# A change to a kernel

A Trainium2 kernel in raw Bass. Each change is traced through the code before it is run; then its result is given, and at the end why.

## The inputs

From the reference program:

~~~python
kernel_name = 'mk_hybrid_d1_jaxref_r8_91c56b'
~~~

The reference program's inputs, by name, type and shape:

~~~text
L0_attn_a_x: float32 [16, 256, 128]
L0_attn_a_W_attn: float32 [128, 384]
L0_attn_a_W_proj: float32 [128, 128]
L0_attn_b_W_in: float32 [128, 512]
L0_attn_b_conv_w: float32 [4, 1, 256]
L0_attn_b_conv_b: float32 [256]
L0_attn_b_W_x: float32 [256, 96]
L0_attn_b_W_dt: float32 [64, 256]
L0_attn_b_b_dt: float32 [256]
L0_attn_b_A_log: float32 [256, 16]
L0_attn_b_D: float32 [256]
L0_attn_b_W_out: float32 [256, 128]
L0_ffn_w_freq_real: float32 [128, 128]
L0_ffn_w_freq_imag: float32 [128, 128]
L0_ffn_bias: float32 [128]
~~~

## The kernel

This version passes the check below. Parts that the changes do not touch are left out, as marked.

~~~python
from contextlib import ExitStack
import numpy as np
import concourse.bass as bass
from concourse import mybir
F32 = mybir.dt.float32
BF16 = mybir.dt.bfloat16
ALU = mybir.AluOpType
ACT = mybir.ActivationFunctionType
AX = mybir.AxisListType
P = 128
B, T, C = 16, 256, 128
TT = T // P
NH, HS, NL = 16, 8, 64
NP = NH // 2
POOLED = T // NL
NITER = 6
ZC = NL + HS
VC = HS + 1
DI, DT = 256, 2
NS, RK, KC = 16, 64, 4
NQ = 2
NU = NS // NQ
SLOTS = 17
UNIT_AT = {0: 0, 1: 1, 3: 2, 4: 3, 6: 4, 7: 5, 9: 6, 10: 7}
DVE_LINKS = (14, 6, 7, 6)
ACT_LINKS = (1, 1, 3, 1)
EPS = 1e-5
YS = 1.75 ** 0.5
LN_MOST = 2.0 ** 62
TAB = {}
_at = 0
for _name, _n in (("ident", P), ("halfsum", P), ("cos", P), ("sin", P), ("nsin", P), ("icos", P),
                  ("insin", P), ("headmask", 4), ("part1", 1), ("part2", 1), ("eps", 1), ("one", 1)):
    TAB[_name] = (_at, _at + _n)
    _at += _n
TABW = _at
def shape_tables():
    tab = np.zeros((P, TABW), np.float32)
    p = np.arange(P)
    angle = 2 * np.pi * (np.outer(p, p) % C) / C
    def put(name, a):
        tab[:, TAB[name][0]:TAB[name][1]] = a
    put("ident", np.eye(P))
    put("halfsum", (p[:, None] // NL == p[None, :] // NL) / YS)
    put("cos", np.cos(angle))
    put("sin", np.sin(angle))
    put("nsin", -np.sin(angle))
    put("icos", np.cos(angle) / C)
    put("insin", -np.sin(angle) / C)
    put("headmask", (p[:, None] // HS % 4 == np.arange(4)[None, :]) / POOLED)
    put("part1", -(p[:, None] // NS >= 1).astype(np.float32))
    put("part2", -(p[:, None] // NS >= 2).astype(np.float32))
    put("eps", EPS)
    put("one", 1.0)
    pick = np.zeros((3 * NS, NS, P), np.float32)
    for r in range(3 * NS):
# ... lines 57 to 59 left out
    def __init__(self, sem, per_batch):
        self.sem, self.per_batch = sem, per_batch
    def start(self, b):
        self.base, self.n = b * self.per_batch, 0
    def __call__(self, eng, ins):
        self.n += 1
        ins.then_inc(self.sem, 1)
        eng.wait_ge(self.sem, self.base + self.n)
def hybrid_layer_kernel(nc, x, W_attn, W_proj, W_in, conv_w, conv_b, W_x, W_dt, b_dt, A_log, D, W_out,
                        w_re, w_im, bias, tab, pick, out):
    ctx = ExitStack()
    with ctx:
        def sb(name, shape, dt=F32):
            return ctx.enter_context(nc.sbuf_tensor(name, shape, dt))
        def sem(name):
            return ctx.enter_context(nc.semaphore(name))
# ... lines 76 to 95 left out
        bias_b = sb("bias_b", [P, C])
        def const(name):
            return tb[:, TAB[name][0]:TAB[name][1]]
        ident = const("ident")
        xin = sb("xin", [P, TT, C])
        a_xn = sb("a_xn", [P, TT, C])
        a_xT = sb("a_xT", [P, T])
        qkT = sb("qkT", [P, 2, T])
        v1 = sb("v1", [P, TT, NH, VC])
        lm = sb("lm", [P, 2, NL])
        qz = sb("qz", [P, 4, NL])
        kz = sb("kz", [P, 4, NL])
        klu = sb("klu", [P, NL])
        nmaxL = sb("nmaxL", [P, 2 * TT * 4])
        EL = sb("EL", [P, 2, TT, 4 * NL])
        nmaxN = sb("nmaxN", [P, NP])
        EN = sb("EN", [P, 4, T])
        ENT = sb("ENT", [P, TT, NP, P])
        nmaxK = sb("nmaxK", [P, NP])
        Kw = sb("Kw", [P, NP, ZC])
        sumK = sb("sumK", [P, NP])
# ... lines 117 to 120 left out
        ELT = sb("ELT", [P, TT, NP, P])
        Yz = sb("Yz", [P, NP, ZC])
# ... lines 123 to 165 left out
        st = [sb(f"st{n}", [P, TT, 6]) for n in range(4)]
        mv = [sb(f"mv{n}", [P, TT, 2]) for n in range(4)]
        rs = [sb(f"rs{n}", [P, 4, TT]) for n in range(4)]
        PS = ctx.enter_context(nc.psum_tensor("PS", [P, 8, 512], F32))
        names = """weights_in tables_in x_in xres_in x_out
            pick_cast expA negA_ready convw_ready wx3_ready filled zeros_ready fT_ps fT_sb ffnM_ps ffnM_sb
            a_xn_ready a_xT_ps a_xT_ready v_ps v_ready qk_ps qk_ready lm_ready
            K_ps K_sub K_exp K_ready N_ps N_max N_exp NT_ps NT_act NT_dve nv_ps w_ready
            cs_ps Y0_ps YZ_ready L_ps L_sub L_exp LT_ps LT_act LT_dve
            heads_go sq_ps A_ready M_ready H_ready cube_ps zp_ready
            y_ps y_ready yT_ps yT_ready proj_ps x1_ready x1b_ready f_xn_ready f_xT_ps f_xT_ready f_ps x2_ready
            m_xn_ready m_xT_ps m_xT_ready conv_ps conv_out res_ps res_out gate_exp gate_cut gate_ready u_ready
            dlr_ps dlr_ready bc_ps bc_hi bc_ready dt_ps abs_read max_ready sp_ready delta_ready du_ready uD_ready sres_ready x2b_ready
            b_ps c_ps c_ready dA_ready dBu_ready h_ready hc_ready hs_ready y_acc ym_ready out_ps x3_ready x3b_ready
            g_xn_ready g_xT_ps g_xT_ready g_ps x4_ready""".split()
        S = {n: sem(n) for n in names}
# ... lines 182 to 185 left out
        NW = 15
        block = ctx.enter_context(nc.Block())
        def pipeline(eng, *stages):
            def turn_of_loop(i, lowest, highest):
                for slot in range(SLOTS):
                    for n, stage in stages:
                        if lowest <= n <= highest:
                            stage(i - n, slot)
            for i in range(3):
                turn_of_loop(i, 0, i)
            with eng.Fori(3, B) as i:
                turn_of_loop(i, 0, 3)
            for i in range(B, B + 3):
                turn_of_loop(i, i - B + 1, 3)
        def pairs(bank):
            return PS[:, bank:bank + 2, :].rearrange("p e (q m) -> p (e q) m", m=P)
        @block.sync
        def _(sp):
            def tokens(ap, b):
                return ap[bass.ds(b, 1), :, :].rearrange("b (t p) c -> p (b t) c", p=P)
            def load_x(b):
                sp.dma_start(xin[:, :, :], tokens(x, b)).then_inc(S["x_in"], 16)
            def load_residual(b):
                sp.dma_start(xres[:, :, :], tokens(x, b)).then_inc(S["xres_in"], 16)
            def store(b):
                sp.wait_ge(S["x4_ready"], b + 1)
                sp.dma_start(tokens(out, b), x4[:, :, :]).then_inc(S["x_out"], 16)
            sp.dma_start(tb[:, :], tab).then_inc(S["tables_in"], 16)
            load_x(0)
            sp.dma_start(wqkv[:, :], W_attn).then_inc(S["weights_in"], 16)
            sp.dma_start(wproj[:, :], W_proj).then_inc(S["weights_in"], 16)
            sp.dma_start(wre[:, :], w_re).then_inc(S["weights_in"], 16)
            sp.dma_start(wim[:, :], w_im).then_inc(S["weights_in"], 16)
            sp.dma_start(win[:, :], W_in).then_inc(S["weights_in"], 16)
            sp.dma_start(convw_b[:, :, :], conv_w.rearrange("k a d -> a k d").broadcast_to([P, KC, DI])
                         ).then_inc(S["weights_in"], 16)
            sp.dma_start(convb[:, :], conv_b.rearrange("(t p) -> p t", p=P),
                         allow_slow_non_contiguous=True).then_inc(S["weights_in"], 16)
            sp.dma_start(wx[:, :, :], W_x.rearrange("(t p) r -> p t r", p=P)).then_inc(S["weights_in"], 16)
            sp.dma_start(wdt[:, :], W_dt).then_inc(S["weights_in"], 16)
            sp.dma_start(bdt[:, :], b_dt.rearrange("(t p) -> p t", p=P),
                         allow_slow_non_contiguous=True).then_inc(S["weights_in"], 16)
            sp.dma_start(negA[:, :, :], A_log.rearrange("(t p) n -> p t n", p=P)).then_inc(S["weights_in"], 16)
            sp.dma_start(dskip[:, :], D.rearrange("(t p) -> p t", p=P),
                         allow_slow_non_contiguous=True).then_inc(S["weights_in"], 16)
            sp.dma_start(wout[:, :, :], W_out.rearrange("(t p) c -> p t c", p=P)).then_inc(S["weights_in"], 16)
            sp.dma_start(bias_b[:, :], bias.rearrange("(a c) -> a c", a=1).broadcast_to([P, C])
                         ).then_inc(S["weights_in"], 16)
            sp.dma_start(pick_f[:, :], pick).then_inc(S["weights_in"], 16)
            def turn_of_loop(i, with_store):
                if not isinstance(i, int) or i < B + 1:
                    if not isinstance(i, int) or i > 1:
                        sp.wait_ge(S["x1_ready"], i - 1)
                    if not isinstance(i, int) or i > 3:
                        sp.wait_ge(S["x_out"], 16 * (i - 3))
                    if not isinstance(i, int) or i > 0:
                        load_residual(i - 1)
                if not isinstance(i, int) or i < B - 1:
                    sp.wait_ge(S["a_xn_ready"], i + 1)
                    load_x(i + 1)
                if with_store:
                    store(i - 3)
            for i in range(4):
                turn_of_loop(i, i == 3)
            with sp.Fori(4, B - 1) as i:
                turn_of_loop(i, True)
            for i in range(B - 1, B + 3):
                turn_of_loop(i, True)
            sp.wait_ge(S["x_out"], 16 * B)
        @block.tensor
        def _(pe):
# ... lines 257 to 272 left out
            def turn(src, bank, done):
                for t in range(TT):
                    mm = pe.transpose(bank[:, t * P:(t + 1) * P], src[:, t, :], ident)
                mm.then_inc(done, 1)
            def project(xT, w, bank, done):
                for t in range(TT):
                    mm = pe.matmul(bank[:, t * C:(t + 1) * C], xT[:, t * P:(t + 1) * P], w,
                                   start=True, stop=True)
                mm.then_inc(done, 1)
            def by_head(bank, lhs, rhs, c0, done):
                order = [(s, 4 * s + p) for p in range(4) for s in range(2)]
                order += [(1 - s, 4 * s + p) for p in range(4) for s in range(2)]
                pe.sem_inc(S["heads_go"], 1)
                for s, q in order:
                    h = slice(s * NL, (s + 1) * NL)
                    mm = pe.matmul(pairs(bank)[h, q, c0:ZC], lhs[h, q, 0:NL], rhs[h, q, c0:ZC],
                                   start=True, stop=True)
                mm.then_inc(done, 1)
            def softmaxes(b, slot):
                if slot == 1:
                    pe.wait_ge(S["a_xn_ready"], b + 1)
                    turn(a_xn, PS[:, 0, :], S["a_xT_ps"])
                if slot == 2:
                    pe.wait_ge(S["a_xT_ready"], b + 1)
                    project(a_xT, wqkv[:, 2 * C:3 * C], PS[:, 1, :], S["v_ps"])
                    for n in range(2):
                        mm = pe.matmul(PS[:, 0, n * T:(n + 1) * T], wqkv[:, n * C:(n + 1) * C], a_xT[:, :],
                                       start=True, stop=True)
                    mm.then_inc(S["qk_ps"], 1)
                if slot in (4, 5):
                    h = slot - 4
                    if h == 0:
                        pe.wait_ge(S["lm_ready"], b + 1)
                    else:
                        pe.wait_ge(S["K_sub"], 2 * b + 1)
                    for jp in range(2):
                        for g in (2 * h, 2 * h + 1):
                            c = slice(32 * g, 32 * g + 32)
                            mm = pe.matmul(PS[:, g % 2, jp * NL:(jp + 1) * NL], qz[c, 2 * jp:2 * jp + 2, :],
                                           klu[c, :], start=True, stop=True)
                    mm.then_inc(S["K_ps"], 1)
                if slot in (6, 8):
                    h = (slot - 6) // 2
                    if h == 0:
                        pe.wait_ge(S["K_sub"], 2 * b + 2)
                    else:
                        pe.wait_ge(S["NT_act"], 2 * b + 1)
                        pe.wait_ge(S["NT_dve"], 2 * b + 1)
                    for jp in range(2):
                        for g in (2 * h, 2 * h + 1):
                            c = slice(32 * g, 32 * g + 32)
                            mm = pe.matmul(PS[:, g % 2, jp * T:(jp + 1) * T], qz[c, 2 * jp:2 * jp + 2, :],
                                           qkT[c, 1, :], start=True, stop=True)
                    mm.then_inc(S["N_ps"], 1)
                if slot in (7, 9):
                    h = (slot - 7) // 2
                    pe.wait_ge(S["N_exp"], 2 * b + h + 1)
                    for t in range(TT):
                        for p in range(4):
                            mm = pe.transpose(PS[:, t, p * P:(p + 1) * P], EN[:, p, t * P:(t + 1) * P], ident)
                        mm.then_inc(S["NT_ps"], 1)
                if slot == 10:
                    pe.wait_ge(S["K_ready"], b + 1)
                    pe.wait_ge(S["NT_dve"], 2 * b + 2)
                    pe.matmul(PS[:, 1, :], const("halfsum"), Kw[:, :, 0:NL], start=True, stop=True
                              ).then_inc(S["cs_ps"], 1)
                    pe.wait_ge(S["NT_act"], 2 * b + 2)
                    for p in range(NP):
                        for t in range(TT):
                            mm = pe.matmul(PS[:, 0, p * 2 * VC:(p + 1) * 2 * VC], ENT[:, t, p, :],
                                           v1[:, t, 2 * p:2 * p + 2, :], start=(t == 0), stop=(t == TT - 1))
                    mm.then_inc(S["nv_ps"], 1)
                if slot == 11:
                    pe.wait_ge(S["w_ready"], b + 1)
                    by_head(0, Kw, Kw, 0, S["Y0_ps"])
                if slot in (12, 14):
                    h = (slot - 12) // 2
                    if h == 0:
                        pe.wait_ge(S["YZ_ready"], b * NITER + 1)
                    else:
                        pe.wait_ge(S["LT_act"], 2 * b + 1)
                        pe.wait_ge(S["LT_dve"], 2 * b + 1)
                    for t in range(TT):
                        for g in (2 * h, 2 * h + 1):
                            c = slice(32 * g, 32 * g + 32)
                            mm = pe.matmul(PS[:, g % 2, t * T:(t + 1) * T], qkT[c, 0, t * P:(t + 1) * P],
                                           kz[c, :, :], start=True, stop=True)
                    mm.then_inc(S["L_ps"], 1)
                if slot in (13, 15):
                    h = (slot - 13) // 2
                    pe.wait_ge(S["L_exp"], 2 * b + h + 1)
                    for t in range(TT):
                        for p in range(4):
                            mm = pe.transpose(PS[:, t, p * P:(p + 1) * P],
                                              EL[:, p // 2, t, p % 2 * P:(p % 2 + 1) * P], ident)
                        mm.then_inc(S["LT_ps"], 1)
            def inverse(b, slot):
                j, cube = slot // 2, slot % 2
                if j < NITER and not cube:
                    pe.wait_ge(S["YZ_ready"], b * NITER + j + 1)
                    if j == 0 and (not isinstance(b, int) or b > 0):
                        pe.wait_ge(S["x2_ready"], b)
                    by_head(2, Yz, Yz, 0, S["sq_ps"])
                if j < NITER and cube:
                    pe.wait_ge(S["M_ready"], b * NITER + j + 1)
                    by_head(2, Az, Mr, NL if j == NITER - 1 else 0, S["cube_ps"])
                if slot == 12:
                    pe.wait_ge(S["zp_ready"], b + 1)
                    pe.wait_ge(S["LT_act"], 2 * b + 2)
                    pe.wait_ge(S["LT_dve"], 2 * b + 2)
                    for t in range(TT):
                        for p in range(NP):
                            at = (t * NP + p) * 2 * VC
                            mm = pe.matmul(PS[:, 2, at:at + 2 * VC], ELT[:, t, p, :], zp[:, p, :],
                                           start=True, stop=True)
                    mm.then_inc(S["y_ps"], 1)
                if slot == 13:
                    pe.wait_ge(S["y_ready"], b + 1)
                    turn(yat[:, :, :, :].rearrange("p t h d -> p t (h d)"), PS[:, 3, :], S["yT_ps"])
                if slot == 14:
                    pe.wait_ge(S["yT_ready"], b + 1)
                    project(yT, wproj[:, :], PS[:, 2, :], S["proj_ps"])
                if slot == 15:
                    pe.wait_ge(S["f_xn_ready"], b + 1)
                    turn(f_xn, PS[:, 3, :], S["f_xT_ps"])
                if slot == 16:
                    pe.wait_ge(S["f_xT_ready"], b + 1)
                    project(f_xT, ffnM[:, :], PS[:, 2, :], S["f_ps"])
            def inner(b, slot):
                bank = PS[:, 4, :]
                if slot == 1:
# ... lines 404 to 438 left out
            def sums(b, slot):
                k = NU - 1 if slot == 11 else UNIT_AT.get(slot, 0) - 1
                if k >= 0:
                    pe.wait_ge(S["hs_ready"], b * NU + k + 1)
                    pe.matmul(PS[:, 7, :], ident, hs[:, k % 2, :, :], start=(k == 0), stop=(k == NU - 1)
                              ).then_inc(S["y_acc"], 1)
            def scans(b, slot):
                if slot in UNIT_AT:
                    k = UNIT_AT[slot]
# ... lines 448 to 478 left out
        def _(act):
            act.preload_act_table_set("natural_log_exp_and_others")
            def copy(dst, src, scale=1.0):
                return act.activation(dst, src, ACT.Copy, scale=scale)
            def first_rstd(b, n):
                act.wait_ge(var_ready[n], b + 1)
                act_link[n](act, act.activation(rs[n][:, 0, :], mv[n][:, :, 1], ACT.Ln, bias=const("eps")))
                act.activation(rs[n][:, 1, :], rs[n][:, 0, :], ACT.Exp, scale=-0.5).then_inc(rs0_ready[n], 1)
            act.wait_ge(S["weights_in"], 16 * NW)
            act.wait_ge(S["tables_in"], 16)
            act.activation(negA[:, :, :], negA[:, :, :], ACT.Exp).then_inc(S["expA"], 1)
            act.wait_ge(S["expA"], 1)
            act.activation(negA[:, :, :], negA[:, :, :], ACT.Copy, scale=-1.0).then_inc(S["negA_ready"], 1)
# ... lines 492 to 499 left out
            def softmaxes(b, slot):
                if slot == 0:
                    act_link[0].start(b)
                    first_rstd(b, 0)
                if slot == 1:
                    act.wait_ge(S["a_xT_ps"], b + 1)
                    copy(a_xT[:, :], PS[:, 0, 0:T]).then_inc(S["a_xT_ready"], 1)
                if slot == 2:
                    act.wait_ge(S["qk_ps"], b + 1)
                    copy(qkT[:, :, :], PS[:, 0, :].rearrange("p (a t) -> p a t", a=2)).then_inc(S["qk_ready"], 1)
                if slot == 5:
                    act.wait_ge(S["K_sub"], 2 * b + 2)
                    act.activation(Kw[:, :, 0:NL], Kw[:, :, 0:NL], ACT.Exp).then_inc(S["K_exp"], 1)
                if slot in (6, 8):
                    h = (slot - 6) // 2
                    act.wait_ge(S["N_max"], 2 * b + h + 1)
                    for p in range(4):
                        ins = act.activation(EN[:, p, :], PS[:, p // 2, p % 2 * T:(p % 2 + 1) * T], ACT.Exp,
                                             bias=nmaxN[:, 4 * h + p:4 * h + p + 1])
                    ins.then_inc(S["N_exp"], 1)
                if slot in (7, 9):
                    h = (slot - 7) // 2
                    act.wait_ge(S["NT_ps"], 4 * b + 2 * h + 1)
                    copy(ENT[:, 0, 4 * h:4 * h + 4, :], PS[:, 0, :].rearrange("p (q m) -> p q m", m=P)
                         ).then_inc(S["NT_act"], 1)
                if slot in (12, 14):
                    h = (slot - 12) // 2
                    act.wait_ge(S["L_sub"], 2 * b + h + 1)
                    act.activation(EL[:, :, :, :], EL[:, :, :, :], ACT.Exp).then_inc(S["L_exp"], 1)
                if slot in (13, 15):
                    h = (slot - 13) // 2
                    act.wait_ge(S["LT_ps"], 4 * b + 2 * h + 1)
                    copy(ELT[:, 0, 4 * h:4 * h + 4, :], PS[:, 0, :].rearrange("p (q m) -> p q m", m=P)
                         ).then_inc(S["LT_act"], 1)
            def inverse(b, slot):
                j, cube = slot // 2, slot % 2
                if slot == 0:
                    act_link[1].start(b)
                if j < NITER and not cube:
                    act.wait_ge(S["sq_ps"], b * NITER + j + 1)
                    copy(Az[:, :, :], pairs(2)[:, :, 0:ZC]).then_inc(S["A_ready"], 1)
                if slot == 13:
                    act.wait_ge(S["yT_ps"], b + 1)
                    copy(yT[:, :], PS[:, 3, 0:T]).then_inc(S["yT_ready"], 1)
                if slot == 14:
                    first_rstd(b, 1)
                if slot == 15:
                    act.wait_ge(S["f_xT_ps"], b + 1)
                    copy(f_xT[:, :], PS[:, 3, 0:T]).then_inc(S["f_xT_ready"], 1)
            def inner(b, slot):
                bank, link = PS[:, 4, :], act_link[2]
                if slot == 0:
# ... lines 552 to 619 left out
            def decays(b, slot):
                if slot in UNIT_AT and UNIT_AT[slot] < NU - 1:
                    decay(b, UNIT_AT[slot] + 1)
            pipeline(act, (1, inverse), (3, copy_c), (0, softmaxes), (2, inner), (3, decays))
        @block.gpsimd
        def _(pool):
            pool.memset(zp[:, :, :], 0.0)
            pool.memset(dA[:, :, :, :, :], 0.0)
            pool.memset(xpT[:, :], 0.0)
            pool.memset(v1[:, :, :, :], 1.0).then_inc(S["filled"], 1)
            pool.wait_ge(S["filled"], 1)
            pool.memset(zp[0:NL, :, HS], YS)
            pool.memset(zp[NL:P, :, VC + HS], YS).then_inc(S["zeros_ready"], 1)
            def biased(b, dst, src, ready, done):
                pool.wait_ge(ready, b + 1)
                pool.tensor_tensor(dst[:, :, :], src[:, :, :], bias_b[:, :].unsqueeze(1).broadcast_to([P, TT, C]),
                                   ALU.add).then_inc(done, 1)
            def inverse(b, slot):
                if slot == 14:
                    biased(b, x1b, x1, S["x1_ready"], S["x1b_ready"])
            def inner(b, slot):
                if slot == 6:
                    pool.wait_ge(S["gate_ready"], b + 1)
                    pool.tensor_tensor(u[:, :, :], vr[:, 0, :, :], gate[:, 0, :, :], ALU.mult
                                       ).then_inc(S["u_ready"], 1)
                if slot == 12:
                    pool.wait_ge(S["sp_ready"], b + 1)
                    pool.wait_ge(S["max_ready"], b + 1)
                    pool.tensor_tensor(delta[:, :, :], spp[:, :, :], spa[:, :, :], ALU.add
                                       ).then_inc(S["delta_ready"], 1)
                    pool.wait_ge(S["delta_ready"], b + 1)
                    pool.tensor_tensor(du[:, :, :], delta[:, :, :], u[:, :, :], ALU.mult
                                       ).then_inc(S["du_ready"], 1)
                if slot == 13:
                    if not isinstance(b, int) or b > 0:
                        pool.wait_ge(S["ym_ready"], b)
                    pool.tensor_tensor(sres[:, :, :], vr[:, 1, :, :], gate[:, 1, :, :], ALU.mult
                                       ).then_inc(S["sres_ready"], 1)
            def scans(b, slot):
                if slot in UNIT_AT:
                    k = UNIT_AT[slot]
                    pool.wait_ge(S["h_ready"], b * NU + k + 1)
                    pool.wait_ge(S["c_ready"], b * NU + k + 1)
                    pool.tensor_tensor(hc[:, :, :, :].rearrange("p d n t -> p d (n t)"),
                                       hst[:, k % 2, :, :, :].rearrange("p d n t -> p d (n t)"),
                                       c_sb[:, k % 2, :, :].rearrange("p n t -> p (n t)").unsqueeze(1)
                                       .broadcast_to([P, DT, NQ * T]), ALU.mult).then_inc(S["hc_ready"], 1)
                    pool.wait_ge(S["hc_ready"], b * NU + k + 1)
                    if k >= 2:
                        pool.wait_ge(S["y_acc"], b * NU + k - 1)
                    pool.tensor_tensor(hs[:, k % 2, :, :], hc[:, :, 0, :], hc[:, :, 1, :], ALU.add
                                       ).then_inc(S["hs_ready"], 1)
                    pool.wait_ge(S["hs_ready"], b * NU + k + 1)
                if slot == 13:
                    biased(b, x3b, x3, S["x3_ready"], S["x3b_ready"])
            pool.wait_ge(S["weights_in"], 16 * NW)
            pool.wait_ge(S["tables_in"], 16)
            pipeline(pool, (1, inverse), (3, scans), (2, inner))
        @block.vector
        def _(dve):
            dve.wait_ge(S["weights_in"], 16 * NW)
            dve.wait_ge(S["tables_in"], 16)
            dve.tensor_tensor(wconv[:, :, :], convw_b[:, :, :],
                              win[:, 0:DI].unsqueeze(1).broadcast_to([P, KC, DI]), ALU.mult
# ... lines 684 to 689 left out
            def statistics(n, src):
                for t in range(TT):
                    ins = dve.bn_stats(st[n][:, t, :], src[:, t, :])
                dve_link[n](dve, ins)
                dve.memset(pause[:, :], 0.0)
                for t in range(TT):
                    ins = dve.bn_aggr(mv[n][:, t, :], st[n][:, t, :])
                ins.then_inc(var_ready[n], 1)
            def normalise(b, n, src, dst, done):
# ... lines 699 to 708 left out
                ins.then_inc(done, 1)
            def spread(ap, n):
                return ap.unsqueeze(2).broadcast_to([ap.shape[0], ap.shape[1], n])
            def add_rows(dst, src, bank, done):
                dve.tensor_tensor(dst[:, :, :], src[:, :, :], bank[:, 0:T].rearrange("p (t c) -> p t c", c=C),
                                  ALU.add).then_inc(done, 1)
            def softmaxes(b, slot):
                link = dve_link[0]
# ... lines 717 to 722 left out
                if slot == 2:
                    dve.wait_ge(S["v_ps"], b + 1)
                    dve.tensor_copy(v1[:, :, :, 0:HS].rearrange("p t h d -> p (t h) d"),
                                    PS[:, 1, 0:T].rearrange("p (t d) -> p t d", d=HS)
                                    ).then_inc(S["v_ready"], 1)
                if slot == 3:
                    dve.wait_ge(S["qk_ready"], b + 1)
                    link(dve, dve.tensor_reduce(lm[:, :, :].rearrange("p a l -> p (a l)"),
                                                qkT[:, :, :].rearrange("p a (l r) -> p (a l) r", r=POOLED),
                                                AX.X, ALU.add))
                    dve.tensor_tensor(qz[:, :, :], lm[:, 0, :].unsqueeze(1).broadcast_to([P, 4, NL]),
                                      spread(const("headmask"), NL), ALU.mult)
                    dve.tensor_scalar(klu[:, :], lm[:, 1, :], 1.0 / POOLED, None, ALU.mult)
                    dve.tensor_tensor(kz[:, :, :], lm[:, 1, :].unsqueeze(1).broadcast_to([P, 4, NL]),
                                      spread(const("headmask"), NL), ALU.mult).then_inc(S["lm_ready"], 1)
                if slot in (4, 5):
                    h = slot - 4
                    dve.wait_ge(S["K_ps"], 2 * b + h + 1)
                    sc = PS[:, 0:2, 0:2 * NL].rearrange("p g (j m) -> p g j m", m=NL)
                    mx = nmaxK[:, 4 * h:4 * h + 4].rearrange("p (g j) -> p g j", j=2)
                    link(dve, dve.tensor_reduce(mx, sc, AX.X, ALU.max, negate=True))
                    dve.tensor_tensor(Kw[:, 4 * h:4 * h + 4, 0:NL].rearrange("p (g j) m -> p g j m", j=2), sc,
                                      mx.unsqueeze(3).broadcast_to([P, 2, 2, NL]), ALU.add
                                      ).then_inc(S["K_sub"], 1)
                if slot in (6, 8):
                    h = (slot - 6) // 2
                    dve.wait_ge(S["N_ps"], 2 * b + h + 1)
                    dve.tensor_reduce(nmaxN[:, 4 * h:4 * h + 4],
                                      PS[:, 0:2, :].rearrange("p g (j t) -> p (g j) t", t=T),
                                      AX.X, ALU.max, negate=True).then_inc(S["N_max"], 1)
                if slot == 6:
                    dve.wait_ge(S["K_exp"], b + 1)
                    link(dve, dve.tensor_reduce(sumK[:, :], Kw[:, :, 0:NL], AX.X, ALU.add))
                    link(dve, dve.reciprocal(rsumK[:, :], sumK[:, :]))
                    dve.tensor_tensor(Kw[:, :, 0:NL], Kw[:, :, 0:NL], spread(rsumK[:, :], NL), ALU.mult
                                      ).then_inc(S["K_ready"], 1)
                if slot in (7, 9):
                    h = (slot - 7) // 2
                    dve.wait_ge(S["NT_ps"], 4 * b + 2 * h + 2)
                    dve.tensor_copy(ENT[:, 1, 4 * h:4 * h + 4, :], PS[:, 1, :].rearrange("p (q m) -> p q m", m=P)
                                    ).then_inc(S["NT_dve"], 1)
                if slot == 10:
                    dve.wait_ge(S["cs_ps"], b + 1)
                    link(dve, dve.tensor_reduce(den[:, :], PS[:, 1, :].rearrange("p (q m) -> p q m", m=NL),
                                                AX.X, ALU.max))
                    dve.reciprocal(rden[:, :], den[:, :])
                    dve.wait_ge(S["nv_ps"], b + 1)
                    nv = PS[:, 0, 0:NP * 2 * VC].rearrange("p (q c) -> p q c", c=2 * VC)
# ... lines 771 to 773 left out
                    link(dve, ins)
                    for s in range(2):
                        h = slice(s * NL, (s + 1) * NL)
                        ins = dve.tensor_tensor(Kw[h, :, NL:ZC], nv[h, :, s * VC:s * VC + HS],
                                                spread(rsumN[h, :], HS), ALU.mult)
                    ins.then_inc(S["w_ready"], 1)
                if slot == 11:
                    dve.wait_ge(S["Y0_ps"], b + 1)
                    dve.tensor_tensor(Yz[:, :, :], pairs(0)[:, :, 0:ZC], spread(rden[:, :], ZC), ALU.mult
                                      ).then_inc(S["YZ_ready"], 1)
                if slot in (12, 14):
                    h = (slot - 12) // 2
                    dve.wait_ge(S["L_ps"], 2 * b + h + 1)
                    flat = PS[:, 0:2, :].rearrange("p a (j m) -> p (a j) m", m=NL)
                    link(dve, dve.tensor_reduce(nmaxL[:, :], flat, AX.X, ALU.max, negate=True))
                    dve.tensor_tensor(EL[:, :, :, :].rearrange("p g t (j m) -> p (g t j) m", m=NL), flat,
                                      spread(nmaxL[:, :], NL), ALU.add).then_inc(S["L_sub"], 1)
                if slot in (13, 15):
                    h = (slot - 13) // 2
                    dve.wait_ge(S["LT_ps"], 4 * b + 2 * h + 2)
                    dve.tensor_copy(ELT[:, 1, 4 * h:4 * h + 4, :], PS[:, 1, :].rearrange("p (q m) -> p q m", m=P)
                                    ).then_inc(S["LT_dve"], 1)
            def inverse(b, slot):
                j, cube, last = slot // 2, slot % 2, slot // 2 == NITER - 1
                c0 = NL if last else 0
                if slot == 0:
                    dve_link[1].start(b)
                    dve.wait_ge(S["YZ_ready"], b * NITER + 1)
                if j < NITER and not cube:
                    dve.wait_ge(S["A_ready"], b * NITER + j + 1)
                    if j > 0:
                        dve.wait_ge(S["YZ_ready"], b * NITER + j + 1)
                    for dst, part, ready in ((Mr, -1.0 / 7.0, "M_ready"), (Hz, -15.0 / 13.0, "H_ready")):
                        dve.scalar_tensor_tensor(out=dst[:, :, c0:ZC], in0=Az[:, :, c0:ZC], scalar=part / YS,
                                                 in1=Yz[:, :, c0:ZC], op0=ALU.mult, op1=ALU.add
                                                 ).then_inc(S[ready], 1)
                if j < NITER and cube:
                    dve.wait_ge(S["cube_ps"], b * NITER + j + 1)
                    dve.wait_ge(S["H_ready"], b * NITER + j + 1)
                    if last:
                        for s in range(2):
                            h = slice(s * NL, (s + 1) * NL)
                            ins = dve.scalar_tensor_tensor(out=zp[h, :, s * VC:s * VC + HS],
                                                           in0=Hz[h, :, NL:ZC], scalar=3.25,
                                                           in1=pairs(2)[h, :, NL:ZC], op0=ALU.mult, op1=ALU.add)
                        ins.then_inc(S["zp_ready"], 1)
                    else:
                        dve.scalar_tensor_tensor(out=Yz[:, :, :], in0=Hz[:, :, :], scalar=3.25,
                                                 in1=pairs(2)[:, :, 0:ZC], op0=ALU.mult, op1=ALU.add
                                                 ).then_inc(S["YZ_ready"], 1)
                if slot == 12:
                    dve.wait_ge(S["y_ps"], b + 1)
                    yp = PS[:, 2, 0:TT * NH * VC].rearrange("p (t c) -> p t c", c=VC)
                    dve_link[1](dve, dve.reciprocal(rsumL[:, :], yp[:, :, HS]))
                    dve.tensor_tensor(yat[:, :, :, :].rearrange("p t h d -> p (t h) d"), yp[:, :, 0:HS],
                                      spread(rsumL[:, :], HS), ALU.mult).then_inc(S["y_ready"], 1)
                if slot == 14:
                    dve.wait_ge(S["proj_ps"], b + 1)
                    dve.wait_ge(S["xres_in"], 16 * b + 16)
                    add_rows(x1, xres, PS[:, 2, :], S["x1_ready"])
                    dve.wait_ge(S["x1_ready"], b + 1)
                    statistics(1, x1)
                if slot == 15:
                    normalise(b, 1, x1, f_xn, S["f_xn_ready"])
                if slot == 16:
                    dve.wait_ge(S["f_ps"], b + 1)
                    dve.wait_ge(S["x1b_ready"], b + 1)
                    add_rows(x2, x1b, PS[:, 2, :], S["x2_ready"])
            def inner(b, slot):
                bank, link = PS[:, 4, :], dve_link[2]
                if slot == 0:
# ... lines 845 to 865 left out
                if slot == 12:
                    dve.scalar_tensor_tensor(out=bcs[:, :, :], in0=bch[:, :, :],
                                             scalar=const("part2")[0:3 * NS, :], in1=bc[:, :, :],
                                             op0=ALU.mult, op1=ALU.add).then_inc(S["bc_ready"], 1)
                if slot == 13:
                    if not isinstance(b, int) or b > 0:
# ... lines 872 to 875 left out
                if slot == 14:
# ... lines 877 to 879 left out
                    dve.wait_ge(S["x2b_ready"], b + 1)
            def scans(b, slot):
                link = dve_link[3]
                if slot == 0:
                    link.start(b)
                    dve.wait_ge(S["du_ready"], b + 1)
                if slot in UNIT_AT:
# ... lines 887 to 899 left out
                    dve.tensor_tensor_scan(hst[:, k % 2, :, :, :].rearrange("p d n t -> p (d n t)"),
                                           dA[:, k % 2, :, :, :].rearrange("p d n t -> p (d n t)"),
                                           dBu[:, k % 2, :, :, :].rearrange("p d n t -> p (d n t)"),
                                           0.0, ALU.mult, ALU.add).then_inc(S["h_ready"], 1)
                if slot == 12:
                    dve.wait_ge(S["y_acc"], b * NU + NU)
# ... lines 906 to 926 left out
_INS = ['L0_attn_a_x', 'L0_attn_a_W_attn', 'L0_attn_a_W_proj', 'L0_attn_b_W_in', 'L0_attn_b_conv_w',
        'L0_attn_b_conv_b', 'L0_attn_b_W_x', 'L0_attn_b_W_dt', 'L0_attn_b_b_dt', 'L0_attn_b_A_log',
        'L0_attn_b_D', 'L0_attn_b_W_out', 'L0_ffn_w_freq_real', 'L0_ffn_w_freq_imag', 'L0_ffn_bias']
def kernel(**inputs):
# ... lines 931 to 937 left out
    for name, a in [(n, inputs[n]) for n in _INS] + [("tab", tab), ("pick", pick)]:
        a = _np.ascontiguousarray(a)
        arrays[f"in_{name}"] = a
        args.append(nc.dram_tensor(f"in_{name}", a.shape, _mybir.dt.from_np(a.dtype), kind="ExternalInput").ap())
    args.append(nc.dram_tensor("out_x", (B, T, C), F32, kind="ExternalOutput").ap())
# ... lines 943 to 946 left out
~~~

## The check

Each version is built for the chip and then run in the instruction-level simulator with its race detector on. The run must end, and the outputs must be finite and agree with the reference within bounds. A version can fail by a data race, a semaphore race, a deadlock, NaN or inf, wrong values, a read of memory that it has not written, or a refusal by the build. The simulator fills memory that was never written with NaN and refuses most reads of bytes that still belong to an earlier tile.

## Change 1, to the kernel above

~~~diff
--- before.py
+++ after.py
@@ -22,7 +22,7 @@
 NU = NS // NQ
 SLOTS = 17
 UNIT_AT = {0: 0, 1: 1, 3: 2, 4: 3, 6: 4, 7: 5, 9: 6, 10: 7}
-DVE_LINKS = (14, 6, 7, 6)
+DVE_LINKS = (12, 6, 7, 6)
 ACT_LINKS = (1, 1, 3, 1)
 EPS = 1e-5
 YS = 1.75 ** 0.5
@@ -30,7 +30,7 @@
 TAB = {}
 _at = 0
 for _name, _n in (("ident", P), ("halfsum", P), ("cos", P), ("sin", P), ("nsin", P), ("icos", P),
-                  ("insin", P), ("headmask", 4), ("part1", 1), ("part2", 1), ("eps", 1), ("one", 1)):
+                  ("insin", P), ("headmask", NH), ("part1", 1), ("part2", 1), ("eps", 1), ("one", 1)):
     TAB[_name] = (_at, _at + _n)
     _at += _n
 TABW = _at
@@ -47,7 +47,7 @@
     put("nsin", -np.sin(angle))
     put("icos", np.cos(angle) / C)
     put("insin", -np.sin(angle) / C)
-    put("headmask", (p[:, None] // HS % 4 == np.arange(4)[None, :]) / POOLED)
+    put("headmask", (p[:, None] // HS == np.arange(NH)[None, :]) / POOLED)
     put("part1", -(p[:, None] // NS >= 1).astype(np.float32))
     put("part2", -(p[:, None] // NS >= 2).astype(np.float32))
     put("eps", EPS)
@@ -103,11 +103,11 @@
         qkT = sb("qkT", [P, 2, T])
         v1 = sb("v1", [P, TT, NH, VC])
         lm = sb("lm", [P, 2, NL])
-        qz = sb("qz", [P, 4, NL])
-        kz = sb("kz", [P, 4, NL])
+        qz = sb("qz", [P, NH, NL])
+        kz = sb("kz", [P, NH, NL])
         klu = sb("klu", [P, NL])
-        nmaxL = sb("nmaxL", [P, 2 * TT * 4])
-        EL = sb("EL", [P, 2, TT, 4 * NL])
+        nmaxL = sb("nmaxL", [P, TT * NH // 2])
+        EL = sb("EL", [P, TT, 8, NL])
         nmaxN = sb("nmaxN", [P, NP])
         EN = sb("EN", [P, 4, T])
         ENT = sb("ENT", [P, TT, NP, P])
@@ -169,7 +169,7 @@
         PS = ctx.enter_context(nc.psum_tensor("PS", [P, 8, 512], F32))
         names = """weights_in tables_in x_in xres_in x_out
             pick_cast expA negA_ready convw_ready wx3_ready filled zeros_ready fT_ps fT_sb ffnM_ps ffnM_sb
-            a_xn_ready a_xT_ps a_xT_ready v_ps v_ready qk_ps qk_ready lm_ready
+            a_xn_ready a_xT_ps a_xT_ready v_ps v_ready qk_ps qk_ready qz_ready kz_ready lm_ready
             K_ps K_sub K_exp K_ready N_ps N_max N_exp NT_ps NT_act NT_dve nv_ps w_ready
             cs_ps Y0_ps YZ_ready L_ps L_sub L_exp LT_ps LT_act LT_dve
             heads_go sq_ps A_ready M_ready H_ready cube_ps zp_ready
@@ -299,39 +299,32 @@
                         mm = pe.matmul(PS[:, 0, n * T:(n + 1) * T], wqkv[:, n * C:(n + 1) * C], a_xT[:, :],
                                        start=True, stop=True)
                     mm.then_inc(S["qk_ps"], 1)
-                if slot in (4, 5):
-                    h = slot - 4
+                if slot == 4:
+                    pe.wait_ge(S["qz_ready"], b + 1)
+                    for p in range(NP):
+                        mm = pe.matmul(PS[:, 0, p * NL:(p + 1) * NL], qz[:, 2 * p:2 * p + 2, :], klu[:, :],
+                                       start=True, stop=True)
+                    mm.then_inc(S["K_ps"], 1)
+                if slot in (5, 7):
+                    h = (slot - 5) // 2
                     if h == 0:
-                        pe.wait_ge(S["lm_ready"], b + 1)
-                    else:
-                        pe.wait_ge(S["K_sub"], 2 * b + 1)
-                    for jp in range(2):
-                        for g in (2 * h, 2 * h + 1):
-                            c = slice(32 * g, 32 * g + 32)
-                            mm = pe.matmul(PS[:, g % 2, jp * NL:(jp + 1) * NL], qz[c, 2 * jp:2 * jp + 2, :],
-                                           klu[c, :], start=True, stop=True)
-                    mm.then_inc(S["K_ps"], 1)
-                if slot in (6, 8):
-                    h = (slot - 6) // 2
-                    if h == 0:
-                        pe.wait_ge(S["K_sub"], 2 * b + 2)
+                        pe.wait_ge(S["K_sub"], b + 1)
                     else:
                         pe.wait_ge(S["NT_act"], 2 * b + 1)
                         pe.wait_ge(S["NT_dve"], 2 * b + 1)
-                    for jp in range(2):
-                        for g in (2 * h, 2 * h + 1):
-                            c = slice(32 * g, 32 * g + 32)
-                            mm = pe.matmul(PS[:, g % 2, jp * T:(jp + 1) * T], qz[c, 2 * jp:2 * jp + 2, :],
-                                           qkT[c, 1, :], start=True, stop=True)
+                    for p in range(4):
+                        q = 8 * h + 2 * p
+                        mm = pe.matmul(PS[:, p // 2, p % 2 * T:(p % 2 + 1) * T], qz[:, q:q + 2, :],
+                                       qkT[:, 1, :], start=True, stop=True)
                     mm.then_inc(S["N_ps"], 1)
-                if slot in (7, 9):
-                    h = (slot - 7) // 2
+                if slot in (6, 8):
+                    h = (slot - 6) // 2
                     pe.wait_ge(S["N_exp"], 2 * b + h + 1)
                     for t in range(TT):
                         for p in range(4):
                             mm = pe.transpose(PS[:, t, p * P:(p + 1) * P], EN[:, p, t * P:(t + 1) * P], ident)
                         mm.then_inc(S["NT_ps"], 1)
-                if slot == 10:
+                if slot == 9:
                     pe.wait_ge(S["K_ready"], b + 1)
                     pe.wait_ge(S["NT_dve"], 2 * b + 2)
                     pe.matmul(PS[:, 1, :], const("halfsum"), Kw[:, :, 0:NL], start=True, stop=True
@@ -342,29 +335,28 @@
                             mm = pe.matmul(PS[:, 0, p * 2 * VC:(p + 1) * 2 * VC], ENT[:, t, p, :],
                                            v1[:, t, 2 * p:2 * p + 2, :], start=(t == 0), stop=(t == TT - 1))
                     mm.then_inc(S["nv_ps"], 1)
-                if slot == 11:
+                if slot == 10:
                     pe.wait_ge(S["w_ready"], b + 1)
                     by_head(0, Kw, Kw, 0, S["Y0_ps"])
-                if slot in (12, 14):
-                    h = (slot - 12) // 2
+                if slot in (11, 13):
+                    h = (slot - 11) // 2
                     if h == 0:
                         pe.wait_ge(S["YZ_ready"], b * NITER + 1)
+                        pe.wait_ge(S["kz_ready"], b + 1)
                     else:
                         pe.wait_ge(S["LT_act"], 2 * b + 1)
                         pe.wait_ge(S["LT_dve"], 2 * b + 1)
                     for t in range(TT):
-                        for g in (2 * h, 2 * h + 1):
-                            c = slice(32 * g, 32 * g + 32)
-                            mm = pe.matmul(PS[:, g % 2, t * T:(t + 1) * T], qkT[c, 0, t * P:(t + 1) * P],
-                                           kz[c, :, :], start=True, stop=True)
+                        mm = pe.matmul(PS[:, t, :], qkT[:, 0, t * P:(t + 1) * P], kz[:, 8 * h:8 * h + 8, :],
+                                       start=True, stop=True)
                     mm.then_inc(S["L_ps"], 1)
-                if slot in (13, 15):
-                    h = (slot - 13) // 2
+                if slot in (12, 14):
+                    h = (slot - 12) // 2
                     pe.wait_ge(S["L_exp"], 2 * b + h + 1)
                     for t in range(TT):
                         for p in range(4):
                             mm = pe.transpose(PS[:, t, p * P:(p + 1) * P],
-                                              EL[:, p // 2, t, p % 2 * P:(p % 2 + 1) * P], ident)
+                                              EL[:, t, 2 * p:2 * p + 2, :], ident)
                         mm.then_inc(S["LT_ps"], 1)
             def inverse(b, slot):
                 j, cube = slot // 2, slot % 2
@@ -507,27 +499,27 @@
                 if slot == 2:
                     act.wait_ge(S["qk_ps"], b + 1)
                     copy(qkT[:, :, :], PS[:, 0, :].rearrange("p (a t) -> p a t", a=2)).then_inc(S["qk_ready"], 1)
-                if slot == 5:
-                    act.wait_ge(S["K_sub"], 2 * b + 2)
+                if slot == 4:
+                    act.wait_ge(S["K_sub"], b + 1)
                     act.activation(Kw[:, :, 0:NL], Kw[:, :, 0:NL], ACT.Exp).then_inc(S["K_exp"], 1)
-                if slot in (6, 8):
-                    h = (slot - 6) // 2
+                if slot in (5, 7):
+                    h = (slot - 5) // 2
                     act.wait_ge(S["N_max"], 2 * b + h + 1)
                     for p in range(4):
                         ins = act.activation(EN[:, p, :], PS[:, p // 2, p % 2 * T:(p % 2 + 1) * T], ACT.Exp,
                                              bias=nmaxN[:, 4 * h + p:4 * h + p + 1])
                     ins.then_inc(S["N_exp"], 1)
-                if slot in (7, 9):
-                    h = (slot - 7) // 2
+                if slot in (6, 8):
+                    h = (slot - 6) // 2
                     act.wait_ge(S["NT_ps"], 4 * b + 2 * h + 1)
                     copy(ENT[:, 0, 4 * h:4 * h + 4, :], PS[:, 0, :].rearrange("p (q m) -> p q m", m=P)
                          ).then_inc(S["NT_act"], 1)
+                if slot in (11, 13):
+                    h = (slot - 11) // 2
+                    act.wait_ge(S["L_sub"], 2 * b + h + 1)
+                    act.activation(EL[:, :, :, :], EL[:, :, :, :], ACT.Exp).then_inc(S["L_exp"], 1)
                 if slot in (12, 14):
                     h = (slot - 12) // 2
-                    act.wait_ge(S["L_sub"], 2 * b + h + 1)
-                    act.activation(EL[:, :, :, :], EL[:, :, :, :], ACT.Exp).then_inc(S["L_exp"], 1)
-                if slot in (13, 15):
-                    h = (slot - 13) // 2
                     act.wait_ge(S["LT_ps"], 4 * b + 2 * h + 1)
                     copy(ELT[:, 0, 4 * h:4 * h + 4, :], PS[:, 0, :].rearrange("p (q m) -> p q m", m=P)
                          ).then_inc(S["LT_act"], 1)
@@ -634,6 +626,12 @@
                 pool.wait_ge(ready, b + 1)
                 pool.tensor_tensor(dst[:, :, :], src[:, :, :], bias_b[:, :].unsqueeze(1).broadcast_to([P, TT, C]),
                                    ALU.add).then_inc(done, 1)
+            def softmaxes(b, slot):
+                if slot == 4:
+                    pool.wait_ge(S["lm_ready"], b + 1)
+                    pool.tensor_tensor(kz[:, :, :], lm[:, 1, :].unsqueeze(1).broadcast_to([P, NH, NL]),
+                                       const("headmask").unsqueeze(2).broadcast_to([P, NH, NL]), ALU.mult
+                                       ).then_inc(S["kz_ready"], 1)
             def inverse(b, slot):
                 if slot == 14:
                     biased(b, x1b, x1, S["x1_ready"], S["x1b_ready"])
@@ -674,7 +672,7 @@
                     biased(b, x3b, x3, S["x3_ready"], S["x3b_ready"])
             pool.wait_ge(S["weights_in"], 16 * NW)
             pool.wait_ge(S["tables_in"], 16)
-            pipeline(pool, (1, inverse), (3, scans), (2, inner))
+            pipeline(pool, (1, inverse), (3, scans), (2, inner), (0, softmaxes))
         @block.vector
         def _(dve):
             dve.wait_ge(S["weights_in"], 16 * NW)
@@ -727,41 +725,37 @@
                                     ).then_inc(S["v_ready"], 1)
                 if slot == 3:
                     dve.wait_ge(S["qk_ready"], b + 1)
-                    link(dve, dve.tensor_reduce(lm[:, :, :].rearrange("p a l -> p (a l)"),
-                                                qkT[:, :, :].rearrange("p a (l r) -> p (a l) r", r=POOLED),
-                                                AX.X, ALU.add))
-                    dve.tensor_tensor(qz[:, :, :], lm[:, 0, :].unsqueeze(1).broadcast_to([P, 4, NL]),
-                                      spread(const("headmask"), NL), ALU.mult)
+                    dve.tensor_reduce(lm[:, :, :].rearrange("p a l -> p (a l)"),
+                                      qkT[:, :, :].rearrange("p a (l r) -> p (a l) r", r=POOLED),
+                                      AX.X, ALU.add).then_inc(S["lm_ready"], 1)
+                    dve.wait_ge(S["lm_ready"], b + 1)
                     dve.tensor_scalar(klu[:, :], lm[:, 1, :], 1.0 / POOLED, None, ALU.mult)
-                    dve.tensor_tensor(kz[:, :, :], lm[:, 1, :].unsqueeze(1).broadcast_to([P, 4, NL]),
-                                      spread(const("headmask"), NL), ALU.mult).then_inc(S["lm_ready"], 1)
-                if slot in (4, 5):
-                    h = slot - 4
-                    dve.wait_ge(S["K_ps"], 2 * b + h + 1)
-                    sc = PS[:, 0:2, 0:2 * NL].rearrange("p g (j m) -> p g j m", m=NL)
-                    mx = nmaxK[:, 4 * h:4 * h + 4].rearrange("p (g j) -> p g j", j=2)
-                    link(dve, dve.tensor_reduce(mx, sc, AX.X, ALU.max, negate=True))
-                    dve.tensor_tensor(Kw[:, 4 * h:4 * h + 4, 0:NL].rearrange("p (g j) m -> p g j m", j=2), sc,
-                                      mx.unsqueeze(3).broadcast_to([P, 2, 2, NL]), ALU.add
+                    dve.tensor_tensor(qz[:, :, :], lm[:, 0, :].unsqueeze(1).broadcast_to([P, NH, NL]),
+                                      spread(const("headmask"), NL), ALU.mult).then_inc(S["qz_ready"], 1)
+                if slot == 4:
+                    dve.wait_ge(S["K_ps"], b + 1)
+                    sc = PS[:, 0, :].rearrange("p (q m) -> p q m", m=NL)
+                    link(dve, dve.tensor_reduce(nmaxK[:, :], sc, AX.X, ALU.max, negate=True))
+                    dve.tensor_tensor(Kw[:, :, 0:NL], sc, spread(nmaxK[:, :], NL), ALU.add
                                       ).then_inc(S["K_sub"], 1)
-                if slot in (6, 8):
-                    h = (slot - 6) // 2
+                if slot in (5, 7):
+                    h = (slot - 5) // 2
                     dve.wait_ge(S["N_ps"], 2 * b + h + 1)
                     dve.tensor_reduce(nmaxN[:, 4 * h:4 * h + 4],
                                       PS[:, 0:2, :].rearrange("p g (j t) -> p (g j) t", t=T),
                                       AX.X, ALU.max, negate=True).then_inc(S["N_max"], 1)
-                if slot == 6:
+                if slot == 5:
                     dve.wait_ge(S["K_exp"], b + 1)
                     link(dve, dve.tensor_reduce(sumK[:, :], Kw[:, :, 0:NL], AX.X, ALU.add))
                     link(dve, dve.reciprocal(rsumK[:, :], sumK[:, :]))
                     dve.tensor_tensor(Kw[:, :, 0:NL], Kw[:, :, 0:NL], spread(rsumK[:, :], NL), ALU.mult
                                       ).then_inc(S["K_ready"], 1)
-                if slot in (7, 9):
-                    h = (slot - 7) // 2
+                if slot in (6, 8):
+                    h = (slot - 6) // 2
                     dve.wait_ge(S["NT_ps"], 4 * b + 2 * h + 2)
                     dve.tensor_copy(ENT[:, 1, 4 * h:4 * h + 4, :], PS[:, 1, :].rearrange("p (q m) -> p q m", m=P)
                                     ).then_inc(S["NT_dve"], 1)
-                if slot == 10:
+                if slot == 9:
                     dve.wait_ge(S["cs_ps"], b + 1)
                     link(dve, dve.tensor_reduce(den[:, :], PS[:, 1, :].rearrange("p (q m) -> p q m", m=NL),
                                                 AX.X, ALU.max))
@@ -777,19 +771,21 @@
                         ins = dve.tensor_tensor(Kw[h, :, NL:ZC], nv[h, :, s * VC:s * VC + HS],
                                                 spread(rsumN[h, :], HS), ALU.mult)
                     ins.then_inc(S["w_ready"], 1)
-                if slot == 11:
+                if slot == 10:
                     dve.wait_ge(S["Y0_ps"], b + 1)
+                    if not isinstance(b, int) or b > 0:
+                        dve.wait_ge(S["H_ready"], b * NITER)
                     dve.tensor_tensor(Yz[:, :, :], pairs(0)[:, :, 0:ZC], spread(rden[:, :], ZC), ALU.mult
                                       ).then_inc(S["YZ_ready"], 1)
-                if slot in (12, 14):
-                    h = (slot - 12) // 2
+                if slot in (11, 13):
+                    h = (slot - 11) // 2
                     dve.wait_ge(S["L_ps"], 2 * b + h + 1)
                     flat = PS[:, 0:2, :].rearrange("p a (j m) -> p (a j) m", m=NL)
                     link(dve, dve.tensor_reduce(nmaxL[:, :], flat, AX.X, ALU.max, negate=True))
-                    dve.tensor_tensor(EL[:, :, :, :].rearrange("p g t (j m) -> p (g t j) m", m=NL), flat,
+                    dve.tensor_tensor(EL[:, :, :, :].rearrange("p t j m -> p (t j) m"), flat,
                                       spread(nmaxL[:, :], NL), ALU.add).then_inc(S["L_sub"], 1)
-                if slot in (13, 15):
-                    h = (slot - 13) // 2
+                if slot in (12, 14):
+                    h = (slot - 12) // 2
                     dve.wait_ge(S["LT_ps"], 4 * b + 2 * h + 2)
                     dve.tensor_copy(ELT[:, 1, 4 * h:4 * h + 4, :], PS[:, 1, :].rearrange("p (q m) -> p q m", m=P)
                                     ).then_inc(S["LT_dve"], 1)
~~~

### Trace

**Step 1. The diff, hunk by hunk.**
- `DVE_LINKS[0]` 14 to 12.
- `headmask` 4 to 16 columns; mask is now `p // HS == n`.
- `qz`, `kz` become [P, 16, 64]; `nmaxL` [P, 16]; `EL` [P, 2, 8, 64].
- New semaphores `qz_ready`, `kz_ready`.
- PE `softmaxes`: one K turn at slot 4 into bank 0; N at 5, 7; NT at 6, 8; cs/nv at 9; Y0 at 10; L at 11, 13; LT at 12, 14.
- ACT: the same slot moves, `K_sub` now one per batch.
- Pool: new `softmaxes` at slot 4 writes `kz`; pipeline gains `(0, softmaxes)`.
- DVE: `lm_ready` moves to the reduction, `qz_ready` is new, K is in one part, slots move by one, and `YZ_ready` work gains a wait on `H_ready`.

**Step 2. Does the link count match 12?** Calls to `link` printed before: slot 3 one, slots 4 and 5 two, slot 6 two, old slot 10 two, L two: 9 of 14, so 5 are in unseen lines. After: slot 3 none, slot 4 one, slot 5 two, slot 9 two, L two: 7, plus 5 is 12. The constant agrees.

**Step 3. Table and head order.** `TAB` widths come from the same loop that fills the table, so `tab` and `tb` follow `TABW` as before. Column n of `qz` is nonzero on partitions 8n to 8n+7. Old group g, pair jp gave heads 4g+2jp and 4g+2jp+1, stored at pair 2g+jp. New K output p uses `qz[:, 2*p:2*p+2, :]`, pair p. The 128-row contraction adds only zero products. N for h=1, p=3 uses q=14, pair 7, at bank 1 columns 256 to 511; `nmaxN[:, 4*h+p]` is column 7. The order is unchanged.

**Step 4. L and EL.** `PS[:, t, :]` receives 8 heads times 64 = 512 columns, 2048 bytes, one bank. `flat` is (t, j), 16 rows, matching `nmaxL` and `EL` as `(t j)`. Transpose p reads `EL[:, t, 2*p:2*p+2, :]`, heads 8h+2p and the next, into `ELT[:, t, 4*h+p]`. Shapes are 128 by 128. The operand has one more dimension than before; its elements are contiguous, and the Trainium skill does not say that a transpose refuses it. An unseen builder check remains a small risk.

**Step 5. Who writes lm, klu, qz before they are read?** DVE reduces into `lm`, increments `lm_ready` and waits b+1 itself, so the same-engine read is fenced. It then writes `klu` and `qz`, with `qz_ready` on the second. DVE is strict FIFO, per the Trainium skill's TensorE page. Thus PE's `wait_ge(S["qz_ready"], b + 1)` covers `klu` as well, the same shape as the former closing increment on `kz`.

**Step 6. Can lm or kz be overwritten too early?** Pool reads `lm` at batch b and increments `kz_ready`. PE waits b+1 before L at slot 11; L increments `L_ps`; DVE waits `L_ps` before it reaches slot 3 of b+1. That closes `lm`. The next `kz` write waits `lm_ready` b+2, behind DVE's `L_ps` wait for 2b+2, so both L reads are done. `qz` is closed by DVE's `N_ps` wait and `klu` by `K_ps`.

**Step 7. The Pool operation.** Its operands are all SBUF, so the rule against PSUM is met. It waits for `tables_in` before the pipeline. In slot 4 it stands behind `scans` unit 3, which needs `h_ready`, `c_ready` and, for `hs`, `y_acc` 2. Printed `sums` issues that second increment at slot 3. Neither needs PE slot 11. Parts of `scans` on other engines are left out and are not guessed at.

**Step 8. Banks 0 and 1.** K writes bank 0 after `qz_ready`, which follows DVE's `qk_ready` wait, so ACT's read is over. N writes both banks after `K_sub` b+1; DVE's V copy from bank 1 is earlier in its order. NT waits `N_exp`, which follows `N_max`. N h=1 waits NT_act and NT_dve 2b+1. cs waits NT_dve 2b+2 for bank 1, nv waits NT_act 2b+2 for bank 0. Y0 waits `w_ready`, L waits `YZ_ready` 6b+1. L h=1 waits LT_act and LT_dve 2b+1. Every reader is fenced.

**Step 9. Kw and K_sub.** K_sub now counts b+1 on PE and ACT, with one increment per batch. ACT increments `K_exp`, DVE waits b+1 at slot 5 and increments `K_ready`; PE waits it at slot 9. No old 2b+1 or 2b+2 K_sub wait survives.

**Step 10. Yz at slot 10 now shares a slot with inverse(b-1), j=5.** That trip reads `Yz` on PE (`by_head(2, Yz, Yz, ...)`) and on DVE. Does the write overtake them? H_ready after batches 0 to b-1 is 6b. For b=1 the wait asks 6, for b=2 it asks 12, for b=15 it asks 90. The last H follows `A_ready`, which follows `sq_ps`, so PE's read is ended as well. The new wait closes the write.

**Step 11. Can that wait hang?** It needs DVE's own inverse(b-1) slot 10 issued first. DVE's `pipeline` call is left out; ACT and Pool print `(1, inverse)` first. With that order the wait is met. `YZ_ready` stands at 6b after slot 9 and reaches 6b+1 here, so inverse(b-1)'s wait for 6b is met by the earlier five updates plus the seed.

**Step 12. ELT at slot 12.** PE's inverse(b-1) reads `ELT` for y at slot 12, where ACT and DVE now also write batch b's first part. Their waits are `LT_ps` 4b+1 and 4b+2. If PE issues inverse first, the y matmuls precede those transposes. The skill's TensorE page says matmuls start and complete in program order, so `LT_ps` also shows the y reads done. PE's stage list is left out, so this ordering rests on an unseen line. The opposite order would make a race; no printed line shows it.

**Step 13. Cross-engine cycle at slots 9 to 12.** DVE slot 9 needs PE slot 9; PE Y0 at 10 needs DVE slot 9. DVE inverse 10 needs `A_ready` from PE's square in slot 10. PE slot 11 needs DVE slot 10 and `kz_ready`. PE inverse 12 needs `zp_ready` from DVE slot 11. The waits only go forward in slots.

**Step 14. EL, EN and ENT reuse.** EL's second write waits `L_ps`, issued after the first transposes. EN's second write follows `N_max`, behind the first transposes too. ENT for b+1 is written after `LT_ps` of b has been seen, past the nv matmuls. SBUF growth is about 6 KiB per partition; the total cannot be formed.

**Step 15. Weighing.** No fault follows from the printed lines. The riskiest new access is the copy into `ELT` at slot 12, closed by `LT_ps` given inverse ahead of softmaxes on PE; the early `Yz` write is closed by the `H_ready` wait. The forecast is a pass, with residual risk in the unseen stage orders and the three-dimensional transpose operand.

Verdict before the run: it passes the check (chance of passing: 80 in 100).

### Result

The version passed the check.

## Why change 1 passed

A near version failed with a data race:

~~~text
RaceCondition: Single-core race (core 0)
WRITE(Yz) without proper synchronization with prior op READ(Yz) which is DVE instruction #91, but this WRITE is only synchronized with DVE instructions through #89.
Prior Instruction I-3214 : DVE TensorScalarPtr out=[dt.float32@Hz_set+64:[[576, 128], [72, 8], [1, 8]]] in=[dt.float32@Az_set+64:[[576, 128], [72, 8], [1, 8]], -0.8722257069443704, dt.float32@Yz_set+64:[[576, 128], [72, 8], [1, 8]]] op0=AluOpType.mult reverse0=False op1=AluOpType.add reverse1=False apply_transpose=False is_tensor_scalar_addr=False is_scalar_tensor_tensor=True is_tensor_tensor_scan=False negate_second_output=False  update:S[H_ready]++1
[cut]
~~~

From that version to this one:

~~~diff
--- before.py
+++ after.py
@@ -774,4 +774,6 @@
                 if slot == 10:
                     dve.wait_ge(S["Y0_ps"], b + 1)
+                    if not isinstance(b, int) or b > 0:
+                        dve.wait_ge(S["H_ready"], b * NITER)
                     dve.tensor_tensor(Yz[:, :, :], pairs(0)[:, :, 0:ZC], spread(rden[:, :], ZC), ALU.mult
                                       ).then_inc(S["YZ_ready"], 1)
~~~

Change 1 computes `Yz` for batch b at slot 10 instead of 11. In the same slot `inverse(b-1, 10)`, j = 5, still reads `Yz`: PE in `by_head(2, Yz, Yz, ...)` and DVE in the two `scalar_tensor_tensor` ops that make `Mr` and `Hz`.

At slot 11 the DVE cube branch of batch b-1 ran `dve.wait_ge(S["H_ready"], b * NITER + j + 1)`, the value 6b counted in the newer batch. That wait likely ordered the write as long as `inverse` came first in the slot; the DVE `pipeline` call is left out. At slot 10 the write stands before that wait.

The near version lacks only the `H_ready` wait, and its message names the pair: WRITE(Yz) against the READ(Yz) of DVE instruction #91, with synchronization reaching only #89. The printed read has 8 columns from offset 64 and `update:S[H_ready]++1`, so it is the last H op.

The added `dve.wait_ge(S["H_ready"], b * NITER)` asks for 6 at b = 1 and 90 at b = 15, the total after that last H op. It also covers PE's read, since that H op follows `A_ready`, which follows `sq_ps`.

The rule comes from the message: DVE queue order alone does not count as synchronization between a read and a later write. The simulator pass settles nothing about the chip.

The trace in hindsight. The forecast was right. Step 10 decided it: it named the early `Yz` write and the `H_ready` wait, and its values 6, 12 and 90 recount correctly. The message confirms the DVE half of that hazard.



Step 8's "Every reader is fenced" was not fully shown: it does not trace PE's slot 1 write to bank 0 in the next batch against ACT's last `LT` copy, and that path runs through the left-out `normalise`. Steps 11 and 12 assumed `inverse` before `softmaxes` on DVE and PE, whose stage lists are left out. Step 2 carried 5 links over from calls not fully printed.

The pass settles, for the simulator, the link count, the transpose operand `EL[:, t, 2 * p:2 * p + 2, :]`, SBUF space and the `ELT` ordering. The chip is not run.

To carry over. When a pipelined write moves to an earlier slot, list the previous batch's reads that now share its slot, and check that a semaphore wait covering the last of them stands before the write, even when reader and writer are both on DVE.
